# A change to a kernel

A Trainium2 kernel in raw Bass. Each change is traced through the code before it is run; then its result is given, and at the end why.

## The inputs

From the reference program:

~~~python
kernel_name = 'mk_conv_seq_d4_conv_nhwc384_r4_5c7c70'
~~~

The reference program's inputs, by name, type and shape:

~~~text
x: float32 [8, 16, 16, 96]
L0_conv_w1: float32 [16, 9, 8, 12, 12, 2]
L0_conv_b1: float32 [16, 9, 8, 12, 2]
L0_conv_norm1_w: float32 [96]
L0_conv_norm1_b: float32 [96]
L0_conv_norm2_w: float32 [96]
L0_conv_norm2_b: float32 [96]
L0_conv_mlp_w1: float32 [96, 384]
L0_conv_mlp_b1: float32 [384]
L0_conv_mlp_w2: float32 [384, 96]
L0_conv_mlp_b2: float32 [96]
L1_conv_Wu: float32 [96, 192]
L1_conv_bu: float32 [192]
L1_conv_Wv: float32 [96, 192]
L1_conv_bv: float32 [192]
L1_conv_Wo: float32 [192, 96]
L1_conv_bo: float32 [96]
L1_conv_r1_pw: float32 [1, 128]
L1_conv_r1_pb: float32 [128]
L1_conv_r1_lw: float32 [3, 128, 128]
L1_conv_r1_lb: float32 [3, 128]
L1_conv_r1_ow: float32 [128, 192]
L1_conv_r1_ob: float32 [192]
L1_conv_r2_pw: float32 [1, 128]
L1_conv_r2_pb: float32 [128]
L1_conv_r2_lw: float32 [3, 128, 128]
L1_conv_r2_lb: float32 [3, 128]
L1_conv_r2_ow: float32 [128, 192]
L1_conv_r2_ob: float32 [192]
L2_conv_ln_g: float32 [96]
L2_conv_ln_b: float32 [96]
L2_conv_w_in: float32 [384, 96]
L2_conv_w_out: float32 [96, 192]
L2_conv_f_wih_fw: float32 [288, 192]
L2_conv_f_whh_fw: float32 [288, 96]
L2_conv_f_bih_fw: float32 [288]
L2_conv_f_bhh_fw: float32 [288]
L2_conv_f_wih_rv: float32 [288, 192]
L2_conv_f_whh_rv: float32 [288, 96]
L2_conv_f_bih_rv: float32 [288]
L2_conv_f_bhh_rv: float32 [288]
L2_conv_b_wih_fw: float32 [288, 192]
L2_conv_b_whh_fw: float32 [288, 96]
L2_conv_b_bih_fw: float32 [288]
L2_conv_b_bhh_fw: float32 [288]
L2_conv_b_wih_rv: float32 [288, 192]
L2_conv_b_whh_rv: float32 [288, 96]
L2_conv_b_bih_rv: float32 [288]
L2_conv_b_bhh_rv: float32 [288]
L3_conv_ln_g: float32 [96]
L3_conv_ln_b: float32 [96]
L3_conv_w_in: float32 [384, 96]
L3_conv_w_out: float32 [96, 192]
L3_conv_f_wih_fw: float32 [288, 192]
L3_conv_f_whh_fw: float32 [288, 96]
L3_conv_f_bih_fw: float32 [288]
L3_conv_f_bhh_fw: float32 [288]
L3_conv_f_wih_rv: float32 [288, 192]
L3_conv_f_whh_rv: float32 [288, 96]
L3_conv_f_bih_rv: float32 [288]
L3_conv_f_bhh_rv: float32 [288]
L3_conv_b_wih_fw: float32 [288, 192]
L3_conv_b_whh_fw: float32 [288, 96]
L3_conv_b_bih_fw: float32 [288]
L3_conv_b_bhh_fw: float32 [288]
L3_conv_b_wih_rv: float32 [288, 192]
L3_conv_b_whh_rv: float32 [288, 96]
L3_conv_b_bih_rv: float32 [288]
L3_conv_b_bhh_rv: float32 [288]
~~~

## The kernel

This version passes the check below. Parts that the changes do not touch are left out, as marked.

~~~python
from contextlib import ExitStack
import numpy as np
import concourse.bass as bass
from concourse import mybir
F32 = mybir.dt.float32
F16 = mybir.dt.float16
BF16 = mybir.dt.bfloat16
ALU = mybir.AluOpType
ACT = mybir.ActivationFunctionType
P = 128
BATCH, SIDE, C = 8, 16, 96
SEQ = SIDE * SIDE
TOKENS = BATCH * SEQ
TILES = TOKENS // P
X_PARTS = 2
HALVES = SEQ // P
BANK = 512
KW = SIDE // 2 + 1
FREQS = SIDE * KW
BLOCKS = 8
BLOCK = C // BLOCKS
QUARTERS = 4
FQ = FREQS // QUARTERS
STACKED = 64 + FQ
COMPLEX = 2 * BLOCK
HIDDEN = 4 * C
CHUNKS = 2
# ... lines 28 to 31 left out
GRUS = ("f_%s_fw", "b_%s_rv", "f_%s_rv", "b_%s_fw")
GATES = 3
STEPS = 8
CHUNK_COUNT = SEQ // STEPS
GROUPS = 2
PER = 2 * BATCH
def flat(ap):
    return ap.rearrange("p a b -> p (a b)")
def split_tokens(ap):
    return ap.rearrange("p (b t) -> p b t", b=BATCH)
class Norm:
    def __init__(self, nc, ctx, name, stream, out, eps, stats, centred=True):
        sb = lambda n, shape: ctx.enter_context(nc.sbuf_tensor(f"{name}_{n}", shape, F32))
        sem = lambda n: ctx.enter_context(nc.semaphore(f"{name}_{n}"))
        self.stream, self.out, self.eps, self.centred = stream, out, eps, centred
        self.stats = stats
# ... lines 48 to 59 left out
    count = 0
# ... lines 61 to 67 left out
        last = e.bn_aggr(n.moments[:, i, :], n.stats[:, i, :])
# ... lines 69 to 88 left out
def early_stats(e, stats, rows, tiles, written, count):
    e.wait_ge(written, count)
    for i in tiles:
        last = e.bn_stats(stats[:, i, :], rows[:, i, :])
    return last
def norm_scalar(e, n):
    e.wait_ge(n.power_ready, 1)
# ... lines 96 to 116 stand in the diff
        w_raw = lagged[:].rearrange("p a n q -> p (a n q)")[0:C, 0:FREQS * COMPLEX]
        w_for = [sb("w_for_re", [C, FREQS, 32]), sb("w_for_im", [C, FREQS, 32])]
        bias = sb("bias", [P, FQ * BLOCKS])
        dft = sb("dft", [P, HALVES, 2 * FREQS])
        idft = sb("idft", [STACKED, 2 * 2 * HALVES, P])
        mask = sb("mask", [C, BLOCKS])
# ... lines 123 to 129 stand in the diff
        w_loaded = sem("w_loaded")
        raw_loaded = sem("raw_loaded")
        chained = sem("chained")
        w_ready = sem("w_ready")
# ... lines 134 to 141 left out
        turned = sem("turned")
        turn_saved_v = sem("turn_saved_v")
        turn_saved_s = sem("turn_saved_s")
# ... lines 145 to 148 left out
        norm = Norm(nc, ctx, "l0n", stream, rows, 1e-5, stats)
        PRODUCT_BANKS = -(-FQ // 8)
        CUTS = (0, 8, 20, FQ)
# ... lines 152 to 159 stand in the diff
        with nc.Block() as block:
            @block.sync
            def _(e):
# ... lines 163 to 165 left out
                e.dma_start(w_raw, d["L0_w1"]).then_inc(raw_loaded, 16)
                e.dma_start(bias[:], d["L0_b1"]).then_inc(w_loaded, 16)
                rpe.load(e, d)
                e.dma_start(idft[:], d["idft"]).then_inc(w_loaded, 16)
# ... lines 170 to 175 stand in the diff
            @block.vector
            def _(e):
                rpe.prepare(e)
                for h in range(X_PARTS):
                    last = early_stats(e, stats, stream, range(h * TILES // X_PARTS, (h + 1) * TILES // X_PARTS), loaded_x[h], 16)
                last.then_inc(stats_ready, 1)
# ... lines 182 to 196 left out
                e.wait_ge(w_loaded, 32)
                bias_v = bias[:].rearrange("p (f n) -> p f n", n=BLOCKS)
                for k in range(PRODUCT_BANKS):
                    f0, f1 = 8 * k, min(FQ, 8 * k + 8)
                    e.wait_ge(products, k + 1)
                    e.tensor_tensor(
                        mixed[:, :, f0:f1].rearrange("p (n b) f -> p f n b", b=BATCH),
# ... lines 204 to 219 stand in the diff
                    e.tensor_tensor(residual[:, tiles], spatial[:, tiles], stream[:, tiles], ALU.add).then_inc(residual_ready, 1)
                    if g == 0:
                        rpe.normalise(e, 1)
                    if g == 2:
                        rpe.turned_copy(e, 1)
                e.wait_ge(residual_ready, len(INVERSE))
            @block.scalar
            def _(e):
                norm_scalar(e, norm)
                e.wait_ge(raw_loaded, 16)
                raw = w_raw.rearrange("p (f o r) -> p f o r", o=BLOCK, r=2)
                pair = [w[:, :, 0:COMPLEX].rearrange("p f (o r) -> p f o r", r=2) for w in w_for]
                e.activation(w_for[0][:, :, 0:COMPLEX], w_raw.rearrange("p (f m) -> p f m", m=COMPLEX),
                             ACT.Copy).then_inc(w_ready, 1)
                e.activation(pair[1][:, :, :, 1], raw[:, :, :, 0], ACT.Copy).then_inc(w_ready, 1)
                e.activation(pair[1][:, :, :, 0], raw[:, :, :, 1], ACT.Copy, scale=-1.0).then_inc(w_ready, 1)
                e.wait_ge(loaded, 48)
                e.wait_ge(shifted, 1)
                for part in range(SPREADS):
                    for n in SPREAD_S:
                        e.activation(share(spread, part)[:, :, :, n, :], share(spectrum, part), ACT.Copy, scale=mask[:, n:n + 1])\
                            .then_inc(spread_ready_s, 1)
                e.wait_ge(biased, PRODUCT_BANKS)
# ... lines 243 to 258 stand in the diff
                    dst = spatial[:].rearrange("p (b s) c -> p s b c", s=HALVES)[:, half, 4 * pair:4 * pair + 4, :]
                    e.activation(dst, src, ACT.Copy).then_inc(spatial_ready, 1)
                    if g < 2:
                        e.activation(flat(lagged[:, g]), ident[:, 0:1].to_broadcast([P, OCTETS * P]), ACT.Copy, scale=0.0)\
                            .then_inc(spread_ready_s, 1)
                e.wait_ge(spread_ready_s, SPREADS * len(SPREAD_S) + 2)
# ... lines 265 to 272 stand in the diff
                        tile = HALVES * b + half
                        e.wait_ge(norm.rows_ready, tile + 1)
                        last = e.matmul(banks[7 - b][0:C, 0:2 * FREQS], rows[:, tile, :], dft[:, half, :],
                                        start=(half == 0), stop=(half == HALVES - 1))
                    last.then_inc(transformed, 1)
# ... lines 278 to 284 stand in the diff
                        if f == CUTS[part]:
                            e.wait_ge(spread_ready, len(SPREAD_V) * (part + 1))
                            e.wait_ge(spread_ready_s, len(SPREAD_S) * (part + 1))
                    for part in range(2):
                        for j in range(QUARTERS):
                            freq = j * FQ + f
                            last = e.matmul(banks[k][32 * j:32 * j + 32, f8 * 64:(f8 + 1) * 64],
                                            w_for[part][:, freq, :], flat(spread[:, 2 * freq + part, :, :]),
# ... lines 293 to 312 stand in the diff
                        rhs = by_freq[:, 4 * pair:4 * pair + 4, :, j * COMPLEX + part:(j + 1) * COMPLEX:2]
                        last = e.matmul(out, idft[:, k * HALVES + half, :], rhs, start=(k == 0), stop=(k == 3))
                    last.then_inc(inverted, 1)
                    if g == 0:
                        rpe.layer(e, 1)
# ... lines 318 to 323 stand in the diff
        sem = lambda n: ctx.enter_context(nc.semaphore("mlp_" + n))
        KH = HIDDEN // P
        NB = TOKENS // BANK
        UP_BANKS = 5
        w1, w2 = sb("w1", [C, HIDDEN]), sb("w2", [P, KH, C])
        b1, b2, affine = sb("b1", [P, KH]), sb("b2", [P, C]), sb("affine", [C, 2])
        xT = sb("xT", [C, TOKENS])
        hidden = sb("hidden", [P, 2, KH, BANK])
        loaded, turned, scaled = sem("loaded"), sem("turned"), sem("scaled")
        up, activated, down, added = sem("up"), sem("activated"), sem("down"), sem("added")
        norm = Norm(nc, ctx, "mlpn", spatial, rows, 1e-5, stats)
        with nc.Block() as block:
# ... lines 336 to 366 left out
            def _(e):
                norm_scalar(e, norm)
                e.wait_ge(loaded, 80)
                for k in range(NB):
                    e.wait_ge(turned, 4 * k + 4)
                    e.activation(xT[:, k * BANK:(k + 1) * BANK], banks[k][0:C, :], ACT.Identity,
                                 scale=affine[:, 0:1], bias=affine[:, 1:2]).then_inc(scaled, 1)
                for k in range(NB):
                    if k >= 2:
                        e.wait_ge(down, k - 1)
                    for m in range(KH):
                        e.wait_ge(up, k * KH + m + 1)
                        e.activation(hidden[:, k % 2, m, :], banks[(k * KH + m) % UP_BANKS][:], ACT.Gelu,
# ... lines 380 to 386 stand in the diff
                        for m in range(KH):
                            n = k * KH + m
                            if n >= UP_BANKS:
                                e.wait_ge(activated, n - UP_BANKS + 1)
                            e.matmul(banks[n % UP_BANKS][:], w1[:, m * P:(m + 1) * P], xT[:, k * BANK:(k + 1) * BANK],
# ... lines 392 to 396 left out
                    if k >= 1:
# ... lines 398 to 401 left out
                        for t in range(4):
                            for m in range(KH):
                                last = e.matmul(banks[UP_BANKS + q % 2][:, t * C:(t + 1) * C],
                                                hidden[:, q % 2, m, t * P:(t + 1) * P], w2[:, m, :],
                                                start=(m == 0), stop=(m == KH - 1))
                        last.then_inc(down, 1)
                    if k == 1:
# ... lines 409 to 414 stand in the diff
        sem = lambda n: ctx.enter_context(nc.semaphore("rpe_" + n))
        self.coef, self.ident = coef, ident
        self.pos = sb("pos", [1, LAGS])
        self.ones = sb("ones", [1, LAGS])
        self.rows = sb("rows", [1, 2, 2, RPE])
# ... lines 420 to 424 left out
        self.stats = sb("stats", [LAGS, 2, 6])
# ... lines 426 to 433 left out
        self.loaded, self.chained, self.product = sem("loaded"), sem("chained"), sem("product")
        self.power_ready, self.guessed, self.y_ready = sem("power_ready"), sem("guessed"), sem("y_ready")
        self.turned, self.y_saved = sem("turned"), sem("y_saved")
# ... lines 437 to 440 left out
        for dst, name in ((self.pos, "pos"), (self.lw, "rpe_lw"), (self.ow, "rpe_ow"), (self.ob, "rpe_ob")):
            e.dma_start(dst[:], d[name]).then_inc(self.loaded, 16)
        e.dma_start(self.rows[:], d["rpe_rows"][:, :, 0:2]).then_inc(self.loaded, 16)
        rows = d["rpe_rows"]
# ... lines 445 to 461 left out
    def turn(self, e, i):
        e.wait_ge(self.y_ready, 2 * i + 2)
        for a in range(2):
            e.transpose(self.turn_bank[:, a, :], self.y[:, a, :], self.ident[0:LAGS, 0:LAGS]).then_inc(self.turned, 1)
# ... lines 466 to 507 left out
    def turned_copy(self, e, i):
        e.wait_ge(self.turned, 2 * i + 2)
        e.tensor_copy(self.y_turned[:], self.turn_bank).then_inc(self.y_saved, 1)
    def finish(self, e):
        e.wait_ge(self.product, 2 * DEPTH + 2 + 2 * CHUNKS)
        e.tensor_tensor(self.coef[:], self.out_bank, self.ob[:].rearrange("p a m -> p m a").unsqueeze(3)
                        .to_broadcast([C, CHUNKS, 2, LAGS]), ALU.add).then_inc(self.finished, 1)
OCTETS = D1 // 8
# ... lines 516 to 522 stand in the diff
        NB = TOKENS // BANK
        xT = sb("xT", [C + 1, TOKENS])
        w_u, b_u = sb("w_u", [C, D1]), sb("b_u", [C, CHUNKS])
        w_v = sb("w_v", [C + 1, D1])
        w_o, b_o = sb("w_o", [C, CHUNKS, C]), sb("b_o", [P, C])
# ... lines 528 to 531 left out
        rows = blocks[:].rearrange("p n q -> p (n q)")[:, 0:TILES * C].rearrange("p (t c) -> p t c", c=C)
        both = sb("both", [C, CHUNKS, TOKENS])
        loaded, turned, copied, ones_ready = sem("loaded"), sem("turned"), sem("copied"), sem("ones_ready")
        v_done, v_ready, u_done, u_ready = sem("v_done"), sem("v_ready"), sem("u_done"), sem("u_ready")
        block_done, block_saved = sem("block_done"), sem("block_saved")
        conv_done, conv_saved = sem("conv_done"), sem("conv_saved")
        back_done, first_saved, both_added = sem("back_done"), sem("first_saved"), sem("both_added")
# ... lines 539 to 546 stand in the diff
        def tiles_of(rows, k):
            first = 8 * (k % 2) + k // 2
            return rows[:, first:first + 2 * 4 - 1:2, :]
        with nc.Block() as block:
            @block.sync
            def _(e):
                for dst, name in ((w_u, "L1_w_u"), (b_u, "L1_b_u"), (w_o, "L1_w_o"), (b_o, "L1_b_o")):
                    e.dma_start(dst[:], d[name]).then_inc(loaded, 16)
                e.dma_start(w_v[0:C], d["L1_w_v"][0:C]).then_inc(loaded, 16)
                e.dma_start(w_v[C:C + 1], d["L1_w_v"][C:C + 1]).then_inc(loaded, 16)
                e.wait_ge(lagged_loaded, 16)
# ... lines 558 to 575 left out
            def _(e):
# ... lines 577 to 585 left out
                for k in range(NB):
                    for m in range(CHUNKS):
                        n = CHUNKS * k + m
                        mine = both[:, m].rearrange("p (b h w) -> p h b w", b=BATCH, h=SIDE)[:, 4 * k:4 * k + 4]
                        by_row = lambda x: x.rearrange("p (h b w) -> p h b w", h=4, b=BATCH)
                        e.wait_ge(first_saved, CHUNKS * NB)
                        e.wait_ge(back_done, CHUNKS * NB + n + 1)
                        e.tensor_tensor(mine, mine, by_row(bank(BACK[1] + n)[0:C, :]), ALU.add)\
                            .then_inc(both_added, 1)
                        e.wait_ge(both_added, n + 1)
                        e.wait_ge(u_ready, CHUNKS * NB)
                        e.tensor_tensor(mine, mine, by_row(u[:, m, k * BANK:(k + 1) * BANK]), ALU.mult).then_inc(gated, 1)
                e.wait_ge(based, 1)
# ... lines 599 to 605 stand in the diff
            @block.scalar
            def _(e):
                norm_scalar(e, norm)
                by_row = xT[0:C].rearrange("p (h b w) -> p b h w", b=BATCH, h=SIDE)
                for k in range(NB):
                    e.wait_ge(turned, 4 * k + 4)
                    e.activation(by_row[:, 2 * k:2 * k + 2], bank(TURNED + k)[0:C, :].rearrange("p (b h w) -> p b h w", b=2, h=SIDE),
                                 ACT.Copy).then_inc(copied, 1)
# ... lines 614 to 620 left out
                for m in range(CHUNKS):
                    for k in range(NB):
                        e.wait_ge(u_done, NB * m + k + 1)
# ... lines 624 to 627 left out
                for m in range(CHUNKS):
                    for k in range(NB):
                        e.wait_ge(back_done, NB * m + k + 1)
# ... lines 631 to 639 stand in the diff
                image = xT[:].rearrange("p (n w) -> p n w", w=SIDE)
                for a, axis in enumerate(ORDER):
                    for i in range(V_GROUPS):
# ... lines 643 to 645 left out
                        for slot in range(2):
                            place = 2 * i + 1 - slot
                            tile = xT[:, place * P:(place + 1) * P] if axis == 0 else image[:, :, place]
                            last = e.matmul(bank(VALUES + n)[:, slot * D1:(slot + 1) * D1], tile, w_v[:], start=True, stop=True)
                        last.then_inc(v_done, 1)
# ... lines 651 to 668 left out
                for a, axis in enumerate(ORDER):
# ... lines 670 to 685 left out
                    for i in range(GROUPS_OF_4):
                        if a == 1:
                            e.wait_ge(first_saved, i + 1)
# ... lines 689 to 691 left out
                        for j in range(4):
                            octet = 4 * i + j
                            last = e.matmul(bank(CONV_AT[a] + i)[:, j * P:(j + 1) * P], blocks[:, octet, :],
# ... lines 695 to 713 stand in the diff
        self.layer = layer
        self.hidden = ctx.enter_context(nc.sbuf_tensor(f"{layer}_w_hidden", [C + 1, 2, n, P], F16))
        self.input = ctx.enter_context(nc.sbuf_tensor(f"{layer}_w_input", [C + 1, 2, n, P], F16))
# ... lines 717 to 722 stand in the diff
        layer = self.layer = weights.layer
        self.weights = weights
        self.hidden_raw = ctx.enter_context(nc.sbuf_tensor(f"{layer}_w_hidden_raw", [C + 1, n, P], F32))
        self.bias_raw = ctx.enter_context(nc.sbuf_tensor(f"{layer}_bias_raw", [C + 1, n, P], F32))
        self.loaded = ctx.enter_context(nc.semaphore(f"{layer}_w_raw_loaded"))
        self.hi_ready = ctx.enter_context(nc.semaphore(f"{layer}_w_hi_ready"))
        self.lo_ready = ctx.enter_context(nc.semaphore(f"{layer}_w_lo_ready"))
    def load(self, e, d):
# ... lines 731 to 734 left out
        e.dma_start(self.weights.inner[:], d[f"{self.layer}_w_inner"]).then_inc(self.weights.raw_loaded, 16)
    def hi(self, e):
        e.wait_ge(self.loaded, 48)
        e.activation(self.weights.hidden[:, 0], self.hidden_raw[:], ACT.Copy).then_inc(self.hi_ready, 1)
        e.activation(self.weights.input[C:C + 1, 0], self.bias_raw[C:C + 1], ACT.Copy).then_inc(self.hi_ready, 1)
    def lo(self, e):
        hidden, bias = self.weights.hidden, self.weights.input[C:C + 1]
        e.wait_ge(self.hi_ready, 1)
        e.tensor_tensor(hidden[:, 1], self.hidden_raw[:], hidden[:, 0], ALU.subtract).then_inc(self.lo_ready, 1)
        e.wait_ge(self.hi_ready, 2)
# ... lines 745 to 751 stand in the diff
        y = sbo("y", [C, CHUNKS, BATCH, SEQ])
        s_tok = lagged[:].rearrange("p a n q -> p (a n q)")[0:C, 0:CHUNKS * TOKENS].rearrange("p (m b t) -> p m b t", m=CHUNKS, b=BATCH)
        w_out = sbo("w_out", [C, CHUNKS, C])
# ... lines 755 to 764 stand in the diff
        NB = TOKENS // BANK
        W_BANKS = len(GRUS) * GATES * P // BANK
        rows = sb("rows", [P, TILES, C])
# ... lines 768 to 785 stand in the diff
                e.dma_start(w_gate[:], d[f"{layer}_w_gate"]).then_inc(loaded, 16)
                e.dma_start(affine[:], d[f"{layer}_ln"]).then_inc(loaded, 16)
                e.dma_start(w_out[:], d[f"{layer}_w_out"]).then_inc(w_loaded, 16)
                if bias_rows is not None:
                    for kept in states:
                        e.dma_start(kept[C:C + 1], d["ones"]).then_inc(bias_rows, 16)
                    e.wait_ge(bias_rows, 16 * GROUPS)
            if bias_rows is not None:
                @block.gpsimd
                def _(e):
                    e.memset(forward[C:C + 1, 0], 1.0)
            @block.vector
            def _(e):
# ... lines 799 to 801 left out
                for k in range(NB):
                    cols = slice(k * BANK, (k + 1) * BANK)
                    e.wait_ge(hi_ready, k + 1)
                    e.tensor_scalar(xT[:, cols], banks[k][0:C, :], affine[:, 0:1], affine[:, 1:2],
# ... lines 806 to 838 stand in the diff
                    e.wait_ge(projected, i + 1)
                    e.activation(gate[:, m, k * BANK:(k + 1) * BANK], banks[GATE_BANKS[i % 5]][0:C, :], ACT.Silu)\
# ... lines 841 to 872 stand in the diff
                    for n, (wp, x) in enumerate(((0, x_hi), (1, x_hi), (0, x_lo))):
                        last = e.matmul(bank, gate_parts[:, wp, m * C:(m + 1) * C], x[:, cols],
                                        start=(n == 0), stop=(n == 2))
                    last.then_inc(projected, 1)
def gru_steps(nc, layer, weights, forward, states, gate, y, s_tok, s_parts):
    with ExitStack() as ctx:
        sb = lambda n, shape, dt=F32: ctx.enter_context(nc.sbuf_tensor(f"{layer}s_{n}", shape, dt))
        sem = lambda n: ctx.enter_context(nc.semaphore(f"{layer}s_{n}"))
        pairs = lambda n, shape, dt=F32: [sb(f"{n}{g}", shape, dt) for g in range(GROUPS)]
        each = lambda n: [sem(f"{n}{g}") for g in range(GROUPS)]
        bank = lambda n: ctx.enter_context(nc.psum_tensor(f"{layer}s_{n}", [P, 4, PER, STEPS], F32))
# ... lines 884 to 903 left out
        y_ready, factors, gated = sem("y_ready"), sem("factors"), sem("gated")
        hi_parted, lo_parted = sem("hi_parted"), sem("lo_parted")
        def part(q, i):
            return i % 2, (q, SEQ - q - STEPS)[i // 2]
# ... lines 908 to 945 left out
                def rest(g, q):
                    e.wait_ge(updated[g], q + 2)
                    e.tensor_tensor(h_lo[g][:, q % 2], states[g][0:C, q + 1, :, 1], h_hi[g][0:C, q + 1],
                                    ALU.subtract).then_inc(lo_ready[g], 1)
# ... lines 950 to 1104 left out
def gru_output(nc, layer, stream, s_parts, w_out_parts, stats, out_dram, stored):
    with ExitStack() as ctx:
        sb = lambda n, shape, dt=F32: ctx.enter_context(nc.sbuf_tensor(f"{layer}o_{n}", shape, dt))
        sem = lambda n: ctx.enter_context(nc.semaphore(f"{layer}o_{n}"))
        NB = TOKENS // BANK
        projected, added = sem("projected"), sem("added")
        banks = [ctx.enter_context(nc.psum_tensor(f"{layer}o_bank{i}", [P, BANK], F32)) for i in range(NB)]
# ... lines 1112 to 1143 left out
def build(nc, d, out):
    with ExitStack() as ctx:
        stream = ctx.enter_context(nc.sbuf_tensor("stream", [P, TILES, C], F32))
        ident = ctx.enter_context(nc.sbuf_tensor("ident", [P, P], F32))
        coef = ctx.enter_context(nc.sbuf_tensor("coef", [C, CHUNKS, 2, LAGS], F32))
        loaded_x = [ctx.enter_context(nc.semaphore(f"loaded_x{h}")) for h in range(X_PARTS)]
        ident_loaded = ctx.enter_context(nc.semaphore("ident_loaded"))
        stats = ctx.enter_context(nc.sbuf_tensor("stats", [P, TILES, 6], F32))
        stored = ctx.enter_context(nc.semaphore("stored"))
        with nc.Block() as block:
            @block.sync
            def _(e):
                x = d["x"].rearrange("(t p) c -> p t c", p=P)
                for h in range(X_PARTS):
                    tiles = slice(h * TILES // X_PARTS, (h + 1) * TILES // X_PARTS)
                    e.dma_start(stream[:, tiles], x[:, tiles]).then_inc(loaded_x[h], 16)
                e.dma_start(ident[:], d["ident"]).then_inc(ident_loaded, 16)
        lagged = ctx.enter_context(nc.sbuf_tensor("lagged", [P, 2, OCTETS, P], F32))
        lagged_loaded = ctx.enter_context(nc.semaphore("lagged_loaded"))
# ... lines 1163 to 1174 stand in the diff
    turns = ((np.outer(h, kh) + np.outer(w, kw)) % SIDE) * (2 * np.pi / SIDE)
    dft = np.stack([np.cos(turns), -np.sin(turns)], axis=2) / SIDE
    dft = dft.reshape(HALVES, P, 2 * FREQS).transpose(1, 0, 2)
# ... lines 1178 to 1215 left out
    for layer in ("L2", "L3"):
# ... lines 1217 to 1246 left out
~~~

## The check

Each version is built for the chip and then run in the instruction-level simulator with its race detector on. The run must end, and the outputs must be finite and agree with the reference within bounds. A version can fail by a data race, a semaphore race, a deadlock, NaN or inf, wrong values, a read of memory that it has not written, or a refusal by the build. The simulator fills memory that was never written with NaN and refuses most reads of bytes that still belong to an earlier tile. The race detector takes semaphore waits and drains, with what follows from them, as order. Queue order serves between TensorE's matmuls and transposes, except in the row-tile case below; on another engine it does not order a compute instruction's write after an earlier compute instruction's read, whatever the distance. It also counts as data races, when nothing orders them, two engines on one PSUM bank and 32-partition quadrant, reads included; two matmuls from different row tiles of one tiling mode into one bank and quadrant; and two Pool instructions in which different Q7 cores both read or both write the same 16 partitions, the cores being counted from each operand's start partition. A wait on an engine's compute instruction covers its earlier compute instructions. Most reads of SBUF or PSUM bytes last written under another tensor's name are refused, padding included.

## Change 1, to the kernel above

~~~diff
--- before.py
+++ after.py
@@ -96,21 +96,25 @@
     e.activation(n.warm[:], n.warm[:], ACT.Sqrt)
     e.wait_ge(n.power_ready, 2)
     e.activation(n.root[:], n.power[:], ACT.Sqrt).then_inc(n.root_ready, 1)
-def transposes(e, n, ident, banks, turned):
+def idle_products(e, bank, ident, count):
+    for _ in range(count):
+        e.matmul(bank[:, 0:P], ident[:], ident[:], start=True, stop=True)
+def transposes(e, n, ident, banks, turned, idle_bank):
     for i in range(TILES):
         e.wait_ge(n.rows_ready, i + 1)
         e.transpose(banks[i // 4][0:C, (i % 4) * P:(i % 4 + 1) * P], n.out[:, i, :], ident[:]).then_inc(turned, 1)
+        if i % 4 == 3:
+            idle_products(e, idle_bank, ident, 1)
 RPE_BANK = 7
-WARM = 10
 def fourier(nc, d, stream, ident, coef, coefs, lagged, lagged_loaded, loaded_x, ident_loaded, stats):
     with ExitStack() as ctx:
-        rows, spatial, residual = (ctx.enter_context(nc.sbuf_tensor("l0_" + n, [P, TILES, C], F32))
-                                   for n in ("rows", "spatial", "residual"))
+        shared = ctx.enter_context(nc.sbuf_tensor("l0_shared", [P, 3 * TILES * C], F32))
+        rows, spatial, residual = (shared[:, i * TILES * C:(i + 1) * TILES * C].rearrange("p (t c) -> p t c", c=C) for i in range(3))
         banks = [ctx.enter_context(nc.psum_tensor(f"l0_bank{i}", [P, BANK], F32)) for i in range(8)]
         rpe = Coefficients(nc, ctx, coef, ident, banks[RPE_BANK])
-        mix_frequencies(nc, d, stream, ident, lagged, loaded_x, ident_loaded, rows, spatial, residual, banks, rpe, stats)
+        mix_frequencies(nc, d, stream, ident, lagged, loaded_x, ident_loaded, shared, rows, spatial, residual, banks, rpe, stats)
         mlp(nc, d, stream, spatial, residual, rows, banks, ident, coef, coefs, lagged_loaded, rpe, stats)
-def mix_frequencies(nc, d, stream, ident, lagged, loaded_x, ident_loaded, rows, spatial, residual, banks, rpe, stats):
+def mix_frequencies(nc, d, stream, ident, lagged, loaded_x, ident_loaded, shared, rows, spatial, residual, banks, rpe, stats):
     with ExitStack() as ctx:
         sb = lambda n, shape, dt=F32: ctx.enter_context(nc.sbuf_tensor("l0_" + n, shape, dt))
         sem = lambda n: ctx.enter_context(nc.semaphore("l0_" + n))
@@ -123,7 +127,8 @@
         affine = sb("affine", [C, 2])
         spectrum = sb("spectrum", [C, 2 * FREQS, BATCH])
         spread = sb("spread", [C, 2 * FREQS, BLOCKS, BATCH])
-        mixed = sb("mixed", [P, BLOCKS * BATCH, FQ])
+        mixed_wide = shared[:, 0:BLOCKS * BATCH * 64].rearrange("p (a f) -> p a f", f=64)
+        mixed = mixed_wide[:, :, 0:FQ]
         by_freq = sb("by_freq", [STACKED, BATCH, BLOCKS, 2 * COMPLEX])
         shift0 = sb("shift0", [C, 1])
         loaded = sem("loaded")
@@ -152,8 +157,11 @@
         SPREADS = len(CUTS) - 1
         SPREAD_V, SPREAD_S = (0, 1, 2, 4, 6), (3, 5, 7)
         TURN_BANKS = 7
-        turn_saved = lambda m: (turn_saved_s if m % 2 else turn_saved_v, 2 * (m // 2 + 1))
-        INVERSE = ((0, 0, 5), (1, 0, 3), (0, 1, 1), (1, 1, 0))
+        INVERSE = ((0, 0, 1), (1, 0, 2), (0, 1, 3), (1, 1, 4))
+        def turned_part(n, s, pair):
+            src = banks[n % TURN_BANKS][64 * s:64 * s + FQ, :].rearrange("p (b j m) -> p b j m", b=4, j=QUARTERS)
+            dst = by_freq[64 * pair:64 * pair + FQ, s::2, n, :].rearrange("p b (j m) -> p b j m", j=2)
+            return dst, src[:, :, 2 * pair:2 * pair + 2, 0:COMPLEX]
         def share(buffer, part):
             dims = "n b" if buffer is spread else "b"
             return buffer[:].rearrange(f"p (j f) {dims} -> p j f {dims}", j=QUARTERS)[:, :, 2 * CUTS[part]:2 * CUTS[part + 1]]
@@ -170,6 +178,7 @@
             @block.gpsimd
             def _(e):
                 e.memset(by_freq[:], 0.0).then_inc(w_ready, 1)
+                e.memset(mixed_wide[:, TILES * C // 64:, FQ:], 0.0).then_inc(w_ready, 1)
                 for w in w_for:
                     e.memset(w[:, :, COMPLEX:32], 0.0).then_inc(w_ready, 1)
                 rpe.guesses(e, 0, 2)
@@ -204,16 +213,11 @@
                         banks[k][:, 0:(f1 - f0) * 64].rearrange("p (f n b) -> p f n b", n=BLOCKS, b=BATCH),
                         bias_v[:, f0:f1, :].unsqueeze(3).to_broadcast([P, f1 - f0, BLOCKS, BATCH]), ALU.add).then_inc(biased, 1)
                 rpe.normalise(e, 0)
-                for m in range(0, 16, 2):
-                    e.wait_ge(turned, m + 1)
-                    n, b0 = m // 2, 4 * (m % 2)
+                for n in range(BLOCKS):
+                    e.wait_ge(turned, n + 1)
                     for pair in range(2):
-                        src = banks[m % TURN_BANKS][0:FQ, :].rearrange("p (b j m) -> p b j m", b=4, j=QUARTERS)
-                        dst = by_freq[64 * pair:64 * pair + FQ, b0:b0 + 4, n, :].rearrange("p b (j m) -> p b j m", j=2)
-                        src = src[:, :, 2 * pair:2 * pair + 2, 0:COMPLEX]
-                        e.tensor_copy(dst, src).then_inc(turn_saved_v, 1)
-                    if m == 12:
-                        rpe.turned_copy(e, 0)
+                        e.tensor_copy(*turned_part(n, 0, pair)).then_inc(turn_saved_v, 1)
+                rpe.turned_copy(e, 0)
                 for g, (half, pair, _) in enumerate(INVERSE):
                     tiles = slice(HALVES * 4 * pair + half, HALVES * 4 * (pair + 1), HALVES)
                     early_stats(e, stats, spatial, range(TILES)[tiles], spatial_ready, g + 1)
@@ -243,16 +247,12 @@
                 for n in range(BLOCKS):
                     part = mixed[:, n * BATCH:(n + 1) * BATCH, :]
                     e.activation(part, part, ACT.Relu).then_inc(relu_done, 1)
-                for m in range(1, 16, 2):
-                    e.wait_ge(turned, m + 1)
-                    n, b0 = m // 2, 4 * (m % 2)
+                for n in range(BLOCKS):
+                    e.wait_ge(turned, n + 1)
                     for pair in range(2):
-                        src = banks[m % TURN_BANKS][0:FQ, :].rearrange("p (b j m) -> p b j m", b=4, j=QUARTERS)
-                        dst = by_freq[64 * pair:64 * pair + FQ, b0:b0 + 4, n, :].rearrange("p b (j m) -> p b j m", j=2)
-                        src = src[:, :, 2 * pair:2 * pair + 2, 0:COMPLEX]
-                        e.activation(dst, src, ACT.Copy).then_inc(turn_saved_s, 1)
+                        e.activation(*turned_part(n, 1, pair), ACT.Copy).then_inc(turn_saved_s, 1)
                 e.wait_ge(ident_loaded, 16)
-                e.wait_ge(w_ready, 6)
+                e.wait_ge(w_ready, 7)
                 for g, (half, pair, bank) in enumerate(INVERSE):
                     e.wait_ge(inverted, g + 1)
                     src = banks[bank][:, 0:4 * C].rearrange("p (b c) -> p b c", b=4)
@@ -265,8 +265,7 @@
             @block.tensor
             def _(e):
                 e.wait_ge(ident_loaded, 16)
-                for _ in range(WARM):
-                    e.matmul(banks[0][:, 0:P], ident[:], ident[:], start=True, stop=True)
+                idle_products(e, banks[0], ident, 10)
                 e.wait_ge(loaded, 48)
                 for b in range(BATCH):
                     for half in range(HALVES):
@@ -278,7 +277,7 @@
                 e.wait_ge(evacuated, 1)
                 rpe.layer(e, 0)
                 e.wait_ge(evacuated, BATCH)
-                e.wait_ge(w_ready, 6)
+                e.wait_ge(w_ready, 7)
                 for f in range(FQ):
                     k, f8 = divmod(f, 8)
                     for part in range(SPREADS):
@@ -293,20 +292,19 @@
                                             start=(part == 0), stop=(part == 1), skip_group_check=True)
                     if f8 == 7 or f == FQ - 1:
                         last.then_inc(products, 1)
-                for m in range(16):
-                    n, b0 = m // 2, 4 * (m % 2)
+                for n in range(BLOCKS):
                     e.wait_ge(relu_done, n + 1)
-                    if m >= TURN_BANKS:
-                        e.wait_ge(*turn_saved(m - TURN_BANKS))
+                    if n >= TURN_BANKS:
+                        e.wait_ge(turn_saved_v, 2 * (n - TURN_BANKS + 1))
+                        e.wait_ge(turn_saved_s, 2 * (n - TURN_BANKS + 1))
                     for b in range(4):
-                        last = e.transpose(banks[m % TURN_BANKS][0:FQ, b * P:(b + 1) * P], mixed[:, n * BATCH + b0 + b, :], ident[:])
+                        last = e.transpose(banks[n % TURN_BANKS][:, b * P:(b + 1) * P],
+                                           flat(mixed_wide[:, n * BATCH + 2 * b:n * BATCH + 2 * b + 2]), ident[:])
                     last.then_inc(turned, 1)
-                    if m == 9:
-                        rpe.turn(e, 0)
+                rpe.turn(e, 0)
                 e.wait_ge(turn_saved_v, 16)
+                e.wait_ge(turn_saved_s, 16)
                 for g, (half, pair, bank) in enumerate(INVERSE):
-                    if g == 2:
-                        e.wait_ge(turn_saved_s, 16)
                     out = banks[bank][:, 0:4 * C].rearrange("p (b n o) -> p b n o", b=4, n=BLOCKS)
                     for k in range(4):
                         j, part = divmod(k, 2)
@@ -318,6 +316,7 @@
                     if g == 2:
                         rpe.turn(e, 1)
                 rpe.layer(e, 2)
+                idle_products(e, banks[5], ident, 4)
 def mlp(nc, d, stream, spatial, residual, rows, banks, ident, coef, coefs, lagged_loaded, rpe, stats):
     with ExitStack() as ctx:
         sb = lambda n, shape, dt=F32: ctx.enter_context(nc.sbuf_tensor("mlp_" + n, shape, dt))
@@ -380,7 +379,9 @@
                                      bias=b1[:, m:m + 1]).then_inc(activated, 1)
             @block.tensor
             def _(e):
-                transposes(e, norm, ident, banks, turned)
+                idle_products(e, banks[6], ident, 6)
+                transposes(e, norm, ident, banks, turned, banks[6])
+                idle_products(e, banks[6], ident, 2)
                 e.wait_ge(scaled, NB)
                 for k in range(NB + 1):
                     if k < NB:
@@ -409,6 +410,7 @@
                         rpe.layer(e, 3)
                     if k == 3:
                         rpe.output(e)
+                idle_products(e, banks[0], ident, 6)
 class Coefficients:
     def __init__(self, nc, ctx, coef, ident, bank):
         sb = lambda n, shape, dt=F32: ctx.enter_context(nc.sbuf_tensor("rpe_" + n, shape, dt))
@@ -516,7 +518,7 @@
 def lagged_layout(coefs, octet, axis):
     flat_coefs = coefs.rearrange("c a l -> (c a l)")
     return bass.AP(flat_coefs.tensor, octet * 2 * LAGS + axis * LAGS, [[1, SIDE], [8 * 2 * LAGS, OCTETS], [1, SIDE]])
-def toeplitz(nc, d, stream, ident, coefs, lagged, lagged_loaded, weights, stats):
+def toeplitz(nc, d, stream, ident, minus, coefs, lagged, lagged_loaded, weights, stats):
     with ExitStack() as ctx:
         sb = lambda n, shape, dt=F32: ctx.enter_context(nc.sbuf_tensor("l1_" + n, shape, dt))
         sem = lambda n: ctx.enter_context(nc.semaphore("l1_" + n))
@@ -539,8 +541,10 @@
         gated, projected, added, based = sem("gated"), sem("projected"), sem("added"), sem("based")
         norm = Norm(nc, ctx, "l1n", stream, rows, 1e-6, stats, centred=False)
         splits = [WeightSplit(nc, ctx, w) for w in weights]
+        later = weights[1]
         banks = [ctx.enter_context(nc.psum_tensor(f"l1_bank{i}", [P, BANK], F32)) for i in range(8)]
-        TURNED, VALUES, INNER, BLOCKS_AT, CONV_AT, BACK, OUT = 0, 4, 20, (28, 40), (34, 54), (46, 60), 68
+        TURNED, VALUES, INNER, BLOCKS_AT, CONV_AT, BACK, OUT = 0, 4, 20, (28, 40), (34, 54), (46, 60), (4, 5, 0, 1)
+        LATER = 62
         bank = lambda n: banks[n % 8]
         V_GROUPS, GROUPS_OF_4 = SIDE // 2, OCTETS // 4
         ORDER = (1, 0)
@@ -599,7 +603,7 @@
                 for k in range(NB):
                     e.wait_ge(projected, k + 1)
                     mine = tiles_of(stream, k)
-                    e.tensor_tensor(mine, mine, bank(OUT + k)[:, 0:4 * C].rearrange("p (t c) -> p t c", c=C), ALU.add)\
+                    e.tensor_tensor(mine, mine, banks[OUT[k]][:, 0:4 * C].rearrange("p (t c) -> p t c", c=C), ALU.add)\
                         .then_inc(added, 1)
                     first = 8 * (k % 2) + k // 2
                     early_stats(e, stats, stream, range(first, first + 8, 2), added, k + 1)
@@ -631,9 +635,16 @@
                         e.activation(both[:, m].rearrange("p (b h w) -> p w h b", b=BATCH, h=SIDE)[:, 4 * k:4 * k + 4],
                                      bank(BACK[0] + NB * m + k)[0:C, :].rearrange("p (w h b) -> p w h b", w=4, h=SIDE), ACT.Copy)\
                             .then_inc(first_saved, 1)
+                e.activation(minus[:], ident[0:C, 0:C], ACT.Copy, scale=-1.0).then_inc(first_saved, 1)
+                for b in range(2):
+                    later.high(e, b, bank(LATER + b))
+                for b in range(2):
+                    later.low(e, b, bank(LATER + b))
             @block.tensor
             def _(e):
-                transposes(e, norm, ident, banks, turned)
+                idle_products(e, banks[7], ident, 8)
+                transposes(e, norm, ident, banks, turned, banks[7])
+                idle_products(e, banks[7], ident, 3)
                 e.wait_ge(loaded, 96)
                 e.wait_ge(ones_ready, 1)
                 e.wait_ge(copied, NB)
@@ -695,19 +706,24 @@
                                             lagged[:, axis, octet, :], start=True, stop=True)
                         last.then_inc(conv_done, 1)
                 back(1)
+                e.wait_ge(later.raw_loaded, 32)
                 for k in range(NB):
                     half = k // 2
                     if k % 2 == 0:
-                        e.wait_ge(gated, 3 * half + 1)
-                        for _ in range(2):
-                            e.matmul(bank(OUT + k)[0:C, :], w_u[:, 0:C], xT[0:C, 0:BANK], start=True, stop=True)
+                        e.wait_ge(both_added, 3 + half)
+                        later.product(e, half, bank(LATER + half))
+                    if k == 2:
+                        e.wait_ge(first_saved, CHUNKS * NB + 1)
+                        later.rest(e, 0, bank(LATER), minus)
                     e.wait_ge(gated, 4 * (half + 1))
                     for t in range(4):
                         tile = HALVES * (4 * (k % 2) + t) + half
                         for m in range(CHUNKS):
-                            last = e.matmul(bank(OUT + k)[:, t * C:(t + 1) * C], both[:, m, tile * P:(tile + 1) * P], w_o[:, m, :],
+                            last = e.matmul(banks[OUT[k]][:, t * C:(t + 1) * C], both[:, m, tile * P:(tile + 1) * P], w_o[:, m, :],
                                             start=(m == 0), stop=(m == CHUNKS - 1))
                     last.then_inc(projected, 1)
+                later.rest(e, 1, bank(LATER + 1), minus)
+                idle_products(e, banks[2], ident, 5)
 class GruWeights:
     def __init__(self, nc, ctx, layer):
         n = len(GRUS) * GATES
@@ -717,6 +733,25 @@
         self.raw = ctx.enter_context(nc.sbuf_tensor(f"{layer}_wih_raw", [C, CHUNKS, n * P], F32))
         self.inner = ctx.enter_context(nc.sbuf_tensor(f"{layer}_inner", [C, CHUNKS, C], F32))
         self.raw_loaded = ctx.enter_context(nc.semaphore(f"{layer}_raw_loaded"))
+        self.summed = ctx.enter_context(nc.semaphore(f"{layer}_w_summed"))
+        self.parted = ctx.enter_context(nc.semaphore(f"{layer}_w_parted"))
+    HIGH, LOW = (1, 2, 5), (3, 4, 6)
+    def part(self, part, b):
+        return self.input[0:C, part].rearrange("p n q -> p (n q)")[:, b * BANK:(b + 1) * BANK]
+    def product(self, e, b, bank):
+        for m in range(CHUNKS):
+            last = e.matmul(bank[0:C, :], self.inner[:, m, :], self.raw[:, m, b * BANK:(b + 1) * BANK],
+                            start=(m == 0), stop=False, skip_group_check=True)
+        last.then_inc(self.summed, 1)
+    def high(self, e, b, bank):
+        e.wait_ge(self.summed, self.HIGH[b])
+        e.activation(self.part(0, b), bank[0:C, :], ACT.Copy).then_inc(self.parted, 1)
+    def rest(self, e, b, bank, minus):
+        e.wait_ge(self.parted, self.HIGH[b])
+        e.matmul(bank[0:C, :], minus[:], self.part(0, b), start=False, stop=True, skip_group_check=True).then_inc(self.summed, 1)
+    def low(self, e, b, bank):
+        e.wait_ge(self.summed, self.LOW[b])
+        e.activation(self.part(1, b), bank[0:C, :], ACT.Copy).then_inc(self.parted, 1)
 class WeightSplit:
     def __init__(self, nc, ctx, weights):
         n = len(GRUS) * GATES
@@ -745,7 +780,7 @@
         e.wait_ge(self.lo_ready, 1)
         e.tensor_tensor(bias[:, 1], self.bias_raw[C:C + 1], bias[:, 0], ALU.subtract).then_inc(self.lo_ready, 1)
         e.wait_ge(self.lo_ready, 2)
-def gru_layer(nc, d, layer, stream, ident, lagged, weights, stats, forward, states, bias_rows, out_dram=None, stored=None):
+def gru_layer(nc, d, layer, stream, ident, minus, lagged, weights, done, stats, forward, states, bias_rows, out_dram=None, stored=None):
     with ExitStack() as outer:
         sbo = lambda n, shape, dt=F32: outer.enter_context(nc.sbuf_tensor(f"{layer}_{n}", shape, dt))
         gate = sbo("gate", [C, CHUNKS, TOKENS])
@@ -755,10 +790,10 @@
         w_out_parts = sbo("w_out_parts", [C, 2, CHUNKS, C], F16)
         s_parts = y[:].bitcast(F16).rearrange("p m b (t k) -> p m b t k", k=2)
         w_loaded = outer.enter_context(nc.semaphore(f"{layer}_w_loaded"))
-        gru_input(nc, d, layer, stream, ident, weights, forward, states, gate, w_out, w_out_parts, w_loaded, stats, bias_rows)
+        gru_input(nc, d, layer, stream, ident, minus, weights, done, forward, states, gate, w_out, w_out_parts, w_loaded, stats, bias_rows)
         gru_steps(nc, layer, weights, forward, states, gate, y, s_tok, s_parts)
         gru_output(nc, layer, stream, s_parts, w_out_parts, stats, out_dram, stored)
-def gru_input(nc, d, layer, stream, ident, weights, forward, states, gate, w_out, w_out_parts, w_loaded, stats, bias_rows):
+def gru_input(nc, d, layer, stream, ident, minus, weights, done, forward, states, gate, w_out, w_out_parts, w_loaded, stats, bias_rows):
     with ExitStack() as ctx:
         sb = lambda n, shape, dt=F32: ctx.enter_context(nc.sbuf_tensor(f"{layer}i_{n}", shape, dt))
         sem = lambda n: ctx.enter_context(nc.semaphore(f"{layer}i_{n}"))
@@ -768,18 +803,16 @@
         xT = sb("xT", [C, TOKENS])
         w_gate = sb("w_gate", [C, D1])
         affine = sb("affine", [C, 2])
-        minus = sb("minus", [C, C], F16)
         gate_parts = sb("gate_parts", [C, 2, D1], F16)
         x_hi, x_lo = flat(forward[0:C, 0]), flat(forward[0:C, 1])
         loaded, turned, scaled, projected = sem("loaded"), sem("turned"), sem("scaled"), sem("projected")
         hi_ready, lo_ready, gate_ready = sem("hi_ready"), sem("lo_ready"), sem("gate_ready")
-        w_summed, w_parted = sem("w_summed"), sem("w_parted")
         gate_parted = sem("gate_parted")
         norm = Norm(nc, ctx, f"{layer}n", stream, rows, 1e-5, stats)
         banks = [ctx.enter_context(nc.psum_tensor(f"{layer}i_bank{i}", [P, BANK], F32)) for i in range(8)]
         order = [(m, k) for k in range(NB) for m in range(CHUNKS)]
         GATE_BANKS = (7, 0, 4, 5, 6)
-        part_of = lambda part, b: weights.input[0:C, part].rearrange("p n q -> p (n q)")[:, b * BANK:(b + 1) * BANK]
+        w_parted = weights.parted
         with nc.Block() as block:
             @block.sync
             def _(e):
@@ -806,33 +839,31 @@
                                     ALU.mult, ALU.add).then_inc(scaled, 1)
                     e.wait_ge(scaled, k + 1)
                     e.tensor_tensor(x_lo[:, cols], xT[:, cols], x_hi[:, cols], ALU.subtract).then_inc(lo_ready, 1)
-                e.wait_ge(w_parted, 2 * W_BANKS + 2)
+                e.wait_ge(w_parted, 2 * W_BANKS + 1)
                 e.tensor_tensor(w_out_parts[:, 1], w_out[:], w_out_parts[:, 0], ALU.subtract)
             @block.scalar
             def _(e):
                 norm_scalar(e, norm)
-                e.activation(minus[:], ident[0:C, 0:C], ACT.Copy, scale=-1.0).then_inc(w_parted, 1)
                 e.wait_ge(loaded, 32)
                 e.activation(gate_parts[:, 0], w_gate[:], ACT.Copy).then_inc(gate_parted, 1)
-                def weight_high(b):
-                    e.wait_ge(w_summed, b + 1)
-                    e.activation(part_of(0, b), banks[4 + b][0:C, :], ACT.Copy).then_inc(w_parted, 1)
-                def weight_low(b):
-                    e.wait_ge(w_summed, W_BANKS + b + 1)
-                    e.activation(part_of(1, b), banks[4 + b][0:C, :], ACT.Copy).then_inc(w_parted, 1)
                 def input_high(k):
                     e.wait_ge(turned, 4 * k + 4)
                     e.activation(x_hi[:, k * BANK:(k + 1) * BANK], banks[k][0:C, :], ACT.Identity,
                                  scale=affine[:, 0:1], bias=affine[:, 1:2]).then_inc(hi_ready, 1)
-                weight_high(0)
+                if done == 0:
+                    for b in range(2):
+                        weights.high(e, b, banks[4 + b])
+                else:
+                    weights.high(e, 2, banks[6])
                 input_high(0)
                 input_high(1)
-                weight_high(1)
+                if done == 0:
+                    for b in range(2):
+                        weights.low(e, b, banks[4 + b])
+                    weights.high(e, 2, banks[6])
                 input_high(2)
                 input_high(3)
-                weight_high(2)
-                for b in range(W_BANKS):
-                    weight_low(b)
+                weights.low(e, 2, banks[6])
                 e.wait_ge(w_loaded, 16)
                 e.activation(w_out_parts[:, 0], w_out[:], ACT.Copy).then_inc(w_parted, 1)
                 for i, (m, k) in enumerate(order):
@@ -841,32 +872,30 @@
                         .then_inc(gate_ready, 1)
             @block.tensor
             def _(e):
-                def weight_product(b):
-                    for m in range(CHUNKS):
-                        last = e.matmul(banks[4 + b][0:C, :], weights.inner[:, m, :], weights.raw[:, m, b * BANK:(b + 1) * BANK],
-                                        start=(m == 0), stop=False, skip_group_check=True)
-                    last.then_inc(w_summed, 1)
                 def turn(tiles):
                     for i in tiles:
                         e.wait_ge(norm.rows_ready, i + 1)
                         e.transpose(banks[i // 4][0:C, (i % 4) * P:(i % 4 + 1) * P], rows[:, i, :], ident[:]).then_inc(turned, 1)
                 e.wait_ge(weights.raw_loaded, 32)
-                weight_product(0)
+                if done == 0:
+                    for b in range(2):
+                        weights.product(e, b, banks[4 + b])
+                else:
+                    weights.product(e, 2, banks[6])
                 turn(range(0, 8))
-                weight_product(1)
+                if done == 0:
+                    for b in range(2):
+                        weights.rest(e, b, banks[4 + b], minus)
+                    weights.product(e, 2, banks[6])
                 turn(range(8, 16))
-                weight_product(2)
-                for b in range(W_BANKS):
-                    e.wait_ge(w_parted, (2, 3, 4)[b])
-                    e.matmul(banks[4 + b][0:C, :], minus[:], part_of(0, b), start=False, stop=True,
-                             skip_group_check=True).then_inc(w_summed, 1)
+                weights.rest(e, 2, banks[6], minus)
                 e.wait_ge(gate_parted, 2)
                 for i, (m, k) in enumerate(order):
                     cols = slice(k * BANK, (k + 1) * BANK)
                     if m == 0:
                         e.wait_ge(lo_ready, k + 1)
                     if i in (2, 3, 4):
-                        e.wait_ge(w_parted, 1 + W_BANKS + i - 1)
+                        e.wait_ge(w_parted, weights.LOW[i - 2])
                     if i >= 5:
                         e.wait_ge(gate_ready, i - 4)
                     bank = banks[GATE_BANKS[i % 5]][0:C, :]
@@ -1163,12 +1192,13 @@
         coefs = nc.dram_tensor("coefs", [D1, 2, LAGS], F32, kind="Internal").ap()
         fourier(nc, d, stream, ident, coef, coefs, lagged, lagged_loaded, loaded_x, ident_loaded, stats)
         weights = [GruWeights(nc, ctx, layer) for layer in ("L2", "L3")]
-        toeplitz(nc, d, stream, ident, coefs, lagged, lagged_loaded, weights, stats)
+        minus = ctx.enter_context(nc.sbuf_tensor("minus", [C, C], F16))
+        toeplitz(nc, d, stream, ident, minus, coefs, lagged, lagged_loaded, weights, stats)
         forward = ctx.enter_context(nc.sbuf_tensor("forward", [C + 1, 2, BATCH, SEQ], F16))
         states = [ctx.enter_context(nc.sbuf_tensor(f"states{g}", [C + 1, SEQ + 1, PER, 2], F32)) for g in range(GROUPS)]
         bias_rows = ctx.enter_context(nc.semaphore("bias_rows"))
-        gru_layer(nc, d, "L2", stream, ident, lagged, weights[0], stats, forward, states, bias_rows)
-        gru_layer(nc, d, "L3", stream, ident, lagged, weights[1], stats, forward, states, None, out.rearrange("(t p) c -> p t c", p=P), stored)
+        gru_layer(nc, d, "L2", stream, ident, minus, lagged, weights[0], 0, stats, forward, states, bias_rows)
+        gru_layer(nc, d, "L3", stream, ident, minus, lagged, weights[1], 2, stats, forward, states, None, out.rearrange("(t p) c -> p t c", p=P), stored)
 def constants():
     h, w = np.divmod(np.arange(SEQ), SIDE)
     kh, kw = np.divmod(np.arange(FREQS), KW)
~~~

### Trace

1. Hunks in order.
   - `idle_products` is added, and `transposes` gains one idle product per four tiles.
   - `rows`, `spatial` and `residual` become slices of one `shared` tensor. `mixed` becomes a 36-of-64 column view of it.
   - `INVERSE` moves to banks 1 to 4. `turned_part` replaces the m-parity copies, a memset of padding is added, and the `w_ready` wait goes from 6 to 7.
   - Eight turn groups replace sixteen, and `rpe.turn(0)` and `turned_copy(0)` come after them.
   - Idle products go to bank 5 (mix end), 6 and 0 (mlp), 7 and 2 (toeplitz).
   - In toeplitz, `OUT` is (4,5,0,1), `LATER` is 62, and `minus` and the first two L3 weight banks are made there.
   - `GruWeights` owns `summed` and `parted`. `gru_input` takes `done` 0 or 2.

2. Layout of `shared`. It has 3·16·96 = 4608 columns. `mixed_wide` takes 64·64 = 4096 of them, and FQ is 144/4 = 36. `rows` is 0..1535, which is exactly a = 0..23 (1536/64 = 24). Who writes columns 36..63 before the transposes read all 128? For a ≥ 24 it is the memset `mixed_wide[:, TILES * C // 64:, FQ:]`. For a < 24 the norm's rows were written there under the same tensor name; the DFT matmuls read all 16 tiles in full, so every column is written. The padding is finite and lands in output partitions 36..63 and 100..127, which `turned_part` never reads.

3. Do `mixed` writes overtake reads of `rows`? Vector waits `products, k + 1`. That comes from PE matmuls queued after all DFT matmuls, and a wait on a PE instruction covers its earlier ones. The writers of `rows` were waited for by PE through `rows_ready`. Both the write-after-read and the write-after-write are ordered.

4. Do `spatial` (1536..3071) and `residual` (3072..4607) overwrite `mixed` early? Scalar writes `spatial` after `inverted >= g+1`. That PE instruction follows all 32 transposes, and they waited `relu_done`. Vector writes `residual` after `spatial_ready`, so it inherits the order. For the Pool memset, scalar waits `w_ready, 7` before its first `spatial` write, and PE waits for it too. The count is by_freq 1, padding 1, two w memsets, three activations = 7. That agrees with the constant.

5. Turn groups. For n = 0 the four transposes take `mixed_wide` rows 2b and 2b+1, 128 contiguous columns, into `[:, b*128:...]`. Partition 64·s + f therefore holds batch 2b+s. `turned_part(n, s, pair)` reads partitions 64s..64s+35, j = 2·pair and 2·pair+1, m < 24. It writes `by_freq[64*pair:..., s::2, n, :]`, four batches of 2·24 = 48 columns. Shapes match and the values go to the former places. The start partitions are 0 and 64 with 36 partitions, which stays inside the upper half.

6. Vector (s=0) and scalar (s=1) now read one bank together. Is that a collision? Vector covers quadrants 0 and 1, scalar quadrants 2 and 3. The Trainium skill's PSUM page says different quadrants of one bank may be accessed at the same time. Their destinations differ in batch parity.

7. Bank reuse: n = 7 takes bank 0 and waits `turn_saved_v >= 2` and `turn_saved_s >= 2`, which are the two copies of n = 0 on each engine. Banks 5 and 6 were evacuated (`evacuated, BATCH`). Banks 0..4 were read before `biased` reached 5, and `relu_done` implies that. Before the inverse both counters must be 16 = 8·2. The removed `if g == 2` wait has simply moved earlier.

8. Cycle over the moved RPE turn? PE does turn(0) after group 7, and it needs `y_ready` from `normalise(0)`, which vector runs before its copies. Vector's 16 copies depend only on `turned`; `turned_copy(0)` then feeds `layer(1)` at g = 0. No cycle appears.

9. Idle banks.
   - Bank 5 at mix end was read for n = 5 under the waits of 16.
   - Bank 6 in mlp is used by PE alone until the down products.
   - Bank 0 at mlp end: its last up product is n = 10. The last down product reads `hidden` of k = 3, hence activations 9..11. The wait itself is left out, but the unchanged read of those bytes needs it.
   - The opening idle products have no wait. Could they meet the previous block's readers? The old `weight_product(0)` wrote bank 4 with only `raw_loaded`, while toeplitz's last adds read banks 4..7. That passed, so blocks are separated.

10. Toeplitz tail. BACK[1] = 60 puts n = 0..7 in banks 4,5,6,7,0,1,2,3. LATER gives banks 6 and 7.
   - k = 0: `both_added >= 3` covers n = 2 (bank 6), then product(0) runs. `gated >= 4` covers banks 4 and 5 for OUT[0] and OUT[1].
   - k = 2: `both_added >= 4` covers bank 7 for product(1). `gated >= 8` covers banks 0 and 1.
   - The final idle bank 2 was n = 6, covered by `gated` 8.

11. Handshake there. product(0) gives `summed` 1 and high(0) gives `parted` 1. product(1) gives 2 and high(1) gives 2. rest(0) waits `first_saved >= 9` (8 plus the `minus` write) and `parted >= 1`, giving `summed` 3. rest(1) gives 4. low(0) and low(1) wait 3 and 4, giving `parted` 3 and 4. Scalar reaches high(0) after its own `minus` write, so nothing waits in a circle.

12. Does another start clear the partial sums in banks 6 and 7? Between product and rest PE writes only 4, 5, 0, 1. The skill's PSUM page limits a start's clearing to the output's own bank, so rest adds. Scalar's high read is waited for before the accumulation.

13. Is L3's raw and inner data there in toeplitz? `splits` covers both layers, and `WeightSplit.load` increments `raw_loaded`. The call lines are left out. `gru_input`'s sync block shows no such load though it needs 32, so the load comes earlier. PE waits 32 explicitly. Bias rows live on partition 96, outside `[0:C]`.

14. L2, done = 0. `summed` runs 1,2 (products), 3,4 (rests), 5 (product 2), 6. `parted` runs 1,2,3,4,5,6, then 7 for `w_out_parts`. Vector waits 2·3+1 = 7. Gate steps i = 2,3,4 use banks 4,5,6 and wait LOW = 3,4,6, exactly the low reads of those banks. Scalar's high(2) follows input_high(1) (`turned` 8), which PE issues before product(2).

15. L3, done = 2: both counters start at 4. product(2) gives 5, high(2) 5, rest(2) 6, low(2) 6, `w_out` 7. Banks 4 and 5 are free of weight work, so waits of 3 and 4 already met are harmless. Was `minus` overwritten? It is allocated in the outer context and written once.

16. Space: `mixed` frees 9216 bytes in the Fourier phase. `minus` adds 192 bytes in toeplitz; that total cannot be formed from the printed lines.

17. Weighing. No fault was found. The riskiest access is the full 128-column transpose over padding that overlays `rows`; the memset from a = 24 with `e.wait_ge(w_ready, 7)` closes it, together with the shared tensor name. Next comes product(0) in bank 6, closed by `e.wait_ge(both_added, 3 + half)`. A pass is forecast, with the remaining doubt in the left-out lines.

Verdict before the run: it passes the check (chance of passing: 87 in 100).

### Result

The version passed the check.

## Why change 1 passed

A near version failed with a data race:

~~~text
RaceCondition: Single-core race (core 0)
READ(l0_by_freq) without proper synchronization with prior op WRITE(l0_by_freq) which is Activation instruction #25, but this READ is only synchronized with Activation instructions through #24.
Prior Instruction I-342 : ACT Activation wait:S[l0_turned]>=2 out=[dt.float32@l0_by_freq_set+432:[[3072, 36], [768, 4], [1, 48]]] in=[dt.float32@l0_bank1_set+32768:[[512, 36], [128, 4], [32, 2], [1, 24]], 0, 1, 0] func=ActivationFunctionType.Copy  update:S[l0_turn_saved_s]++1
[cut]
~~~

From that version to this one:

~~~diff
--- before.py
+++ after.py
@@ -304,7 +304,6 @@
                 rpe.turn(e, 0)
                 e.wait_ge(turn_saved_v, 16)
+                e.wait_ge(turn_saved_s, 16)
                 for g, (half, pair, bank) in enumerate(INVERSE):
-                    if g == 2:
-                        e.wait_ge(turn_saved_s, 16)
                     out = banks[bank][:, 0:4 * C].rearrange("p (b n o) -> p b n o", b=4, n=BLOCKS)
                     for k in range(4):
~~~

The easiest place to break was the handover of `by_freq` from scalar to PE. The old `m` loop gave scalar only `b0 = 4`, that is batches 4 to 7. The first two entries of `INVERSE` read only batches 0 to 3, so a scalar wait at `g == 2` was enough. Now `turned_part(n, 1, pair)` writes `s::2`, the odd batches, so the first inverse reads batches 1 and 3 from scalar. `e.wait_ge(turn_saved_s, 16)` before the `INVERSE` loop covers all 8·2 copies.

The near version kept that wait inside `if g == 2:`. Its message names the Activation write at offset 432 with steps `[768, 4]`, reading `l0_bank1`. One batch is 8·48 = 384 elements, so 432 is batch 1, n = 1, with every second batch following. The order reached only instruction #24. This fits the bank-reuse wait for n = 7, `turn_saved_s` at 2, which covers the two copies of n = 0. Copy #25, the first of n = 1, was uncovered. The reader is likely the first inverse matmul; the printed part does not name it.

The rule comes from the message and the check's text: a read on another engine needs a wait that covers the write.

On a chip. No chip run of this version is shown, and a pass in the simulator leaves that open.

The trace in hindsight. The forecast was right. Step 7 decided it: both counters reach 16 before the inverse. It said the wait "has simply moved earlier" without drawing out that steps 5 and 6, odd batches on scalar, make the move necessary. Step 17 ranked the padding and bank 6 above this handover.

Step 12 is false: "Between product and rest PE writes only 4, 5, 0, 1". Between `product(0)` and `rest(0)` it also writes bank 7 through `product(1)`, and before `rest(1)` it writes bank 6 through `rest(0)`. Each is another bank, so the partial sums stand.

Step 13, the load, rested on left-out lines. Step 9 inferred block separation from a passing kernel and used a left-out wait. The pass settles these for the simulator, and the space doubt of step 16.

To carry over. When work is re-split between two engines along another axis, such as batch halves becoming even and odd batches, recompute which engine wrote what each consumer reads. A wait placed late for the old split may have to stand before the first consumer.
